# A change to a kernel

A Trainium2 kernel in raw Bass. Each change is traced through the code before it is run; then its result is given, and at the end why.

## The inputs

The reference program's inputs, by name, type and shape:

~~~text
x: float32 [16, 128, 128]
fside_Bx1x1024x16_0: float32 [16, 1, 128, 16]
cond_1024: float32 [16, 128]
L0_cond_W: float32 [128, 128]
L0_cond_fc_bias: float32 [128]
L0_ffn_W1: float32 [512, 128]
L0_ffn_b1: float32 [512]
L0_ffn_W2: float32 [128, 512]
L0_ffn_b2: float32 [128]
L1_cond_Wxz: float32 [128, 128]
L1_cond_bxz: float32 [128]
L1_cond_Whz: float32 [128, 128]
L1_cond_bhz: float32 [128]
L1_cond_Wxr: float32 [128, 128]
L1_cond_bxr: float32 [128]
L1_cond_Whr: float32 [128, 128]
L1_cond_bhr: float32 [128]
L1_cond_Wxh: float32 [128, 128]
L1_cond_bxh: float32 [128]
L1_cond_Whh: float32 [128, 128]
L1_cond_bhh: float32 [128]
L1_cond_Whq: float32 [128, 128]
L1_cond_bhq: float32 [128]
L1_ffn_router_w: float32 [32, 128]
L1_ffn_router_b: float32 [32]
L1_ffn_weights1: float32 [32, 128, 32]
L1_ffn_bias1: float32 [32, 32]
L1_ffn_weights2: float32 [32, 32, 128]
L1_ffn_bias2: float32 [32, 128]
~~~

## The kernel

This version passes the check below. Parts that the changes do not touch are left out, as marked.

~~~python
from contextlib import ExitStack
import numpy as np
import concourse.bass as bass
from concourse import mybir
F32 = mybir.dt.float32
BF16 = mybir.dt.bfloat16
F16 = mybir.dt.float16
U32 = mybir.dt.uint32
ALU = mybir.AluOpType
ACT = mybir.ActivationFunctionType
AX = mybir.AxisListType
B, T, C = 16, 128, 128
R = 16
FF = 4 * C
NF = FF // C
E, HE = 32, 32
NE = E * HE // 128
STEPS = 16
K = T // STEPS
N = STEPS * B
EPS = 1e-5
LOW_RANK_SCALE = 1.0 / (C * R)
OFF = 1e30
V_FC, V_COND, V_B1, V_B2, V_BHQ, V_E1 = 0, 1, 1 + B, 1 + B + NF, 2 + B + NF, 3 + B + NF
NV = V_E1 + NE
WXR, WXZ, WXH, WHR, WHZ, WHH, WHQ = range(7)
GATES = 3
def cols(k, n=N):
    return slice(k * n, (k + 1) * n) if isinstance(k, int) else bass.ds(k * n, n)
def build(nc, xT, vT, early, vectors, ffn, gru, gate_bias, consts, expand, router,
          w1, w2, bias1, bias2, outT):
    ctx = ExitStack()
    with ctx:
        def sb(name, shape, dt=F32):
            return ctx.enter_context(nc.sbuf_tensor(name, shape, dt))
        def bank(name):
            return ctx.enter_context(nc.psum_tensor(name, [128, 512], F32))
        def sem(name):
            return ctx.enter_context(nc.semaphore(name))
# ... lines 40 to 74 left out
        gru_lo = sb("gru_lo", [128, WHQ, C], F16)
        w1_hi = sb("w1_hi", [128, NE * 128], F16)
        w1_lo = sb("w1_lo", [128, NE * 128], F16)
        w2_hi = sb("w2_hi", [128, NE, C], F16)
        w2_lo = sb("w2_lo", [128, NE, C], F16)
        router_hi = sb("router_hi", [128, E], F16)
        router_lo = sb("router_lo", [128, E], F16)
        ident = sb("ident", [128, 128], BF16)
        expand_off = sb("expand_off", [E + 3, NE * 128], BF16)
        b1res = sb("b1res", [1, 2, NE * 128])
        b1part = sb("b1part", [1, 3, NE * 128], BF16)
# ... lines 86 to 96 left out
        y_sb = sb("y_sb", [128, N])
        y_hi = sb("y_hi", [128, N], F16)
        y_lo = sb("y_lo", [128, N], F16)
        lg = sb("lg", [128, 2, E])
        top = sb("top", [128, 2, 8])
        idx = sb("idx", [128, 2, 8], U32)
        pen = sb("pen", [128, 2, 96], BF16)
        penT = sb("penT", [E, N], BF16)
        maskT = sb("maskT", [96, N], BF16)
        res = sb("res", [128, 2, N])
# ... lines 107 to 128 left out
        ZH_bank = [bank("ZH0"), bank("ZH1")]
        F_bank = [bank("F0"), bank("F1")]
        O_bank = bank("O")
        L_bank = bank("L")
        vv_bank = [F_bank[0], F_bank[1], R_bank[0], R_bank[1]]
        pre_bank = [ZH_bank[0], ZH_bank[1], O_bank, L_bank]
        maskT_ps = L_bank[:, 320:320 + N // 2].bitcast(BF16)
        last_hid_bank = [R_bank[0], ZH_bank[0], F_bank[0], F_bank[1]]
        last_out_bank = [R_bank[1], ZH_bank[1]]
        x_in = [sem(f"x_in{i}") for i in range(4)]
# ... lines 139 to 152 left out
        whq_mm, y2_made, logit_mm, logits_made, top_made, idx_made, pen_made = (sem(n) for n in
            ("whq_mm", "y2_made", "logit_mm", "logits_made", "top_made", "idx_made", "pen_made"))
        turn_mm, masks_made, exp_hid_mm, exp_relu, exp_out_mm, res_made, out_sent = (sem(n) for n in
            ("turn_mm", "masks_made", "exp_hid_mm", "exp_relu", "exp_out_mm", "res_made", "out_sent"))
        r_mm, z_mm, cand_mm = sem("r_mm"), sem("z_mm"), sem("cand_mm")
        r_made, z_made, cand_made = sem("r_made"), sem("z_made"), sem("cand_made")
# ... lines 159 to 171 left out
        last_y_mm, last_y, last_y_hi, last_y_lo, last_logit_mm, last_logits, last_top, last_idx = (
            sem("last_" + n) for n in ("y_mm", "y", "y_hi", "y_lo", "logit_mm", "logits", "top", "idx"))
        last_pen, last_turn_mm, last_masks, last_hid_mm, last_hi, last_lo, last_out_mm, last_res, last_sent = (
            sem("last_" + n) for n in ("pen", "turn_mm", "masks", "hid_mm", "hi", "lo", "out_mm", "res", "sent"))
        block = ctx.enter_context(nc.Block())
        def hist_col(par, t):
            if t < 0:
                par, t = 1 - par, STEPS - 1
            return hist[:, par, t * B:(t + 1) * B]
        @block.sync
        def _(sp):
            sp.dma_start(v_sb[:], vT).then_inc(v_in, 16)
            for i in range(4):
                sp.dma_start(x_sb[:, 4 * i:4 * i + 4, :], xT[:, 4 * i:4 * i + 4, :]).then_inc(x_in[i], 16)
            sp.dma_start(router_sb[:], router).then_inc(router_in, 16)
            sp.dma_start(w2_sb[:], w2).then_inc(w2_in, 16)
            sp.dma_start(b2_sb[:], bias2).then_inc(b2_in, 16)
            sp.dma_start(b1_sb[:], bias1).then_inc(b1_in, 16)
            def store(f, par):
                sp.wait_ge(res_made, f + 1)
                sp.dma_start(outT[:, cols(f)], res[:, par, :]).then_inc(out_sent, 16)
                sp.wait_ge(out_sent, 16 * f + 16)
            for f in range(K - 1):
                store(f, f % 2)
                if f == 4:
                    sp.wait_ge(b1_step, 5 * NE * 128 // N)
                    for i in range(3):
                        sp.dma_start(expand_off[E + i:E + i + 1, :], b1part[:, i, :]).then_inc(b1_rows, 16)
            for h in range(2):
                sp.wait_ge(last_res, h + 1)
                sp.dma_start(outT[:, (K - 1) * N + h * 128:(K - 1) * N + (h + 1) * 128],
                             res[:, (K - 1) % 2, h * 128:(h + 1) * 128]).then_inc(last_sent, 16)
            sp.wait_ge(last_sent, 32)
        @block.gpsimd
        def _(pool):
# ... lines 207 to 209 left out
            nc.gpsimd.memset(ones3[:], 1.0).then_inc(ones_set, 1)
            def g_low(n):
                pool.wait_ge(g_hi_made, n)
                nc.gpsimd.tensor_tensor(g_lo[:, cols(n)], g[:, cols(n)], g_hi[:, cols(n)],
                                        ALU.subtract).then_inc(g_lo_made, 1)
            def x1_low(n):
                pool.wait_ge(x1_hi_made, n)
                nc.gpsimd.tensor_tensor(x1_lo[:], x1[:, cols(n)], x1_hi[:], ALU.subtract).then_inc(x1_lo_made, 1)
            def ffn_low(n, j):
                pool.wait_ge(ffn_hi, (n - 1) * NF + j + 1)
                nc.gpsimd.tensor_tensor(hid_lo[:, j, :], hid[:, j % 2, :], hid_hi[:, j, :],
                                        ALU.subtract).then_inc(ffn_lo, 1)
            def y_low(q):
                pool.wait_ge(y_hi_made, q + 1)
                nc.gpsimd.tensor_tensor(y_lo[:], y_sb[:], y_hi[:], ALU.subtract).then_inc(y_lo_made, 1)
            def expert_low(q, c):
                pool.wait_ge(exp_hi, q * NE + c + 1)
                nc.gpsimd.tensor_tensor(hid_lo[:, c % 4, :], hid[:, c % 2, :], hid_hi[:, c % 4, :],
                                        ALU.subtract).then_inc(exp_lo, 1)
            pool.wait_ge(gb_in, 16)
            pool.wait_ge(const_in, 16)
            flat = gb_sb[:].rearrange("p s g c -> p s (g c)")
            pick = const_sb[:, 224:227]
            t_t, t_s = nc.gpsimd.tensor_tensor, nc.gpsimd.tensor_scalar
            t_t(gsum[:], flat[:, 0, :], flat[:, 1, :], ALU.add).then_inc(gb_step, 1)
            pool.wait_ge(gb_step, 1)
            t_s(gpart[:, 0, :], gsum[:], 0.0, None, ALU.add).then_inc(gb_step, 1)
            pool.wait_ge(gb_step, 2)
            t_t(gres[:, 0, :], gsum[:], gpart[:, 0, :], ALU.subtract).then_inc(gb_step, 1)
            pool.wait_ge(gb_step, 3)
            t_s(gpart[:, 1, :], gres[:, 0, :], 0.0, None, ALU.add).then_inc(gb_step, 1)
            pool.wait_ge(gb_step, 4)
            t_t(gres[:, 1, :], gres[:, 0, :], gpart[:, 1, :], ALU.subtract).then_inc(gb_step, 1)
            t_s(gpick[:, 0, :], gpart[:, 0, :], pick[0:3, 0:1], None, ALU.mult).then_inc(gb_step, 1)
            t_s(gpick[:, 1, :], gpart[:, 1, :], pick[0:3, 1:2], None, ALU.mult).then_inc(gb_step, 1)
            pool.wait_ge(gb_step, 7)
            t_s(gpick[:, 2, :], gres[:, 1, :], pick[0:3, 2:3], None, ALU.mult).then_inc(gb_step, 1)
            t_t(gpick[:, 3, :], gpick[:, 0, :], gpick[:, 1, :], ALU.add).then_inc(gb_step, 1)
            pool.wait_ge(gb_step, 9)
            t_t(gbias3[:], gpick[:, 2, :], gpick[:, 3, :], ALU.add).then_inc(gb_step, 1)
            g_low(1)
            def chunk(k, first, experts, ffn, more_g):
                if ffn:
                    ffn_low(k + 1, 0)
                    ffn_low(k + 1, 1)
                if experts:
                    y_low(k - 1)
                if ffn:
                    for j in range(2, NF):
                        ffn_low(k + 1, j)
                    x1_low(k + 1)
                if more_g:
                    g_low(k + 2)
                if first:
                    for hi_made, full, hi, lo in ((w1_hi_made, w1_sb[:], w1_hi[:], w1_lo[:]),
                                                  (w2_hi_made, w2_sb[:], w2_hi[:], w2_lo[:]),
                                                  (router_hi_made, router_sb[:, 0, :], router_hi[:], router_lo[:])):
                        pool.wait_ge(hi_made, 1 if hi_made is router_hi_made else 2)
                        nc.gpsimd.tensor_tensor(lo, full, hi, ALU.subtract).then_inc(w_lo_made, 1)
                if experts:
                    for c in range(NE):
                        expert_low(k - 1, c)
            chunk(0, True, False, True, True)
            for k in range(1, K - 1):
                chunk(k, False, True, True, k + 2 < K)
            chunk(K - 1, False, True, False, False)
        @block.scalar
        def _(act):
            act.dma_start(wt_sb[:], early).then_inc(early_in, 16)
            act.dma_start(vec[:], vectors).then_inc(vec_in, 16)
            act.dma_start(ffn_sb[:], ffn).then_inc(ffn_in, 16)
            act.dma_start(gru_sb[:], gru).then_inc(gru_in, 16)
            act.dma_start(expand_sb[:], expand).then_inc(expand_in, 16)
            act.dma_start(w1_sb[:], w1).then_inc(w1_in, 16)
            def ffn_hidden_relu(n, j):
                act.wait_ge(ffn_hid_mm, n * NF + j + 1)
                if j >= 2:
                    if isinstance(n, int) and n == 0:
                        act.wait_ge(ffn0_out, j - 1)
                    else:
                        act.wait_ge(ffn_lo, (n - 1) * NF + j - 1)
                nc.scalar.activation(hid[:, j % 2, :], F_bank[j % 2][:, 0:N], ACT.Relu,
                                     bias=vec[:, V_B1 + j:V_B1 + j + 1]).then_inc(ffn_relu, 1)
            def y_evacuate(q):
                act.wait_ge(whq_mm, q + 1)
                nc.scalar.activation(y_sb[:], L_bank[:, 0:N], ACT.Identity,
                                     bias=vec[:, V_BHQ:V_BHQ + 1]).then_inc(y2_made, 1)
            def expert_relu(q, c):
                act.wait_ge(exp_hid_mm, q * NE + c + 1)
                if c >= 2:
                    act.wait_ge(exp_lo, q * NE + c - 1)
                nc.scalar.activation(hid[:, c % 2, :], F_bank[c % 2][:, 0:N], ACT.Relu,
                                     bias=vec[:, V_E1 + c:V_E1 + c + 1]).then_inc(exp_relu, 1)
            def last_y_evacuate(h):
                act.wait_ge(last_y_mm, h + 1)
                nc.scalar.activation(y_last[:, h, :], L_bank[:, 0:128], ACT.Identity,
                                     bias=vec[:, V_BHQ:V_BHQ + 1]).then_inc(last_y, 1)
            def last_relu(h, c):
                act.wait_ge(last_hid_mm, h * NE + c + 2)
                nc.scalar.activation(hid_last_hi[:, h, c:c + 2, :],
                                     last_hid_bank[c // 2][:, 0:256].rearrange("p (c n) -> p c n", c=2),
                                     ACT.Relu).then_inc(last_hi, 1)
            for i in range(4):
                act.wait_ge(pre_made, i + 1)
                nc.scalar.activation(g[:].rearrange("p (t b) -> p b t", b=B)[:, 4 * i:4 * i + 4, :],
                                     pre[:, i % 2, :, :], ACT.Gelu).then_inc(g_made, 1)
            for j in range(NF):
                ffn_hidden_relu(0, j)
            def gru_chunk(k, par, experts, ffn, last=False):
                for t in range(STEPS):
                    p = t % 2
                    act.wait_ge(r_mm, k * STEPS + t + 1)
                    nc.scalar.activation(r_sb[:, p, :], R_bank[par][:, t * B:(t + 1) * B],
                                         ACT.Sigmoid).then_inc(r_made, 1)
                    act.wait_ge(z_mm, k * STEPS + t + 1)
                    nc.scalar.activation(z_sb[:, p, :], ZH_bank[par][:, t * B:(t + 1) * B],
                                         ACT.Sigmoid).then_inc(z_made, 1)
                    if experts and t == 1:
                        y_evacuate(k - 1)
                    if last and t == 9:
                        last_y_evacuate(0)
                    act.wait_ge(cand_mm, k * STEPS + t + 1)
                    nc.scalar.activation(cand[:, p, :], ZH_bank[par][:, N + t * B:N + (t + 1) * B],
                                         ACT.Tanh).then_inc(cand_made, 1)
                    if ffn and t < NF:
                        ffn_hidden_relu(k + 1, t)
                    if experts and 7 <= t < 7 + NE:
                        expert_relu(k - 1, t - 7)
            gru_chunk(0, 0, False, True)
# ... lines 339 to 348 left out
        def _(dve):
            def x1_evacuate(n):
                if isinstance(n, int) and n == 0:
                    dve.wait_ge(ffn0_out, NF)
                else:
                    dve.wait_ge(ffn_out_mm, n)
                nc.vector.scalar_tensor_tensor(
                    out=x1[:, cols(n)].rearrange("p (t b) -> p t b", b=B),
                    in0=O_bank[:, 0:N].rearrange("p (t b) -> p t b", b=B),
                    scalar=vec[:, V_B2:V_B2 + 1],
                    in1=x_sb[:, :, cols(n, STEPS)].rearrange("p b t -> p t b"),
                    op0=ALU.add, op1=ALU.add).then_inc(x1_made, 1)
            def logits(q):
                dve.wait_ge(logit_mm, q + 1)
                nc.vector.tensor_tensor(
                    lg[:], L_bank[:, N:N + 2 * E].rearrange("p (i e) -> p i e", i=2),
                    router_sb[:, 1:2, :].broadcast_to([128, 2, E]), ALU.add).then_inc(logits_made, 1)
            def best_logit(q):
                dve.wait_ge(logits_made, q + 1)
                for i in range(2):
                    nc.vector.max(top[:, i, :], lg[:, i, :]).then_inc(top_made, 1)
            def best_expert(q):
                dve.wait_ge(top_made, 2 * q + 2)
                for i in range(2):
                    nc.vector.max_index(idx[:, i, :], top[:, i, :], lg[:, i, :]).then_inc(idx_made, 1)
            def penalties(q):
                dve.wait_ge(idx_made, 2 * q + 2)
                for i in range(2):
                    nc.vector.tensor_scalar(pen[:, i, :], const_sb[:, 128:224], idx[:, i, 0:1], 1.0,
                                            ALU.is_equal, ALU.subtract).then_inc(pen_made, 1)
            def masks(q):
                dve.wait_ge(turn_mm, q + 1)
                nc.vector.tensor_copy(penT[:], maskT_ps[0:E, :]).then_inc(masks_made, 1)
                nc.vector.tensor_scalar(maskT[:], maskT_ps[0:96, :], 1.0, None, ALU.add).then_inc(masks_made, 1)
            def finish(f, par):
                dve.wait_ge(exp_out_mm, f * NE + NE)
                if not isinstance(f, int) or f >= 2:
                    dve.wait_ge(out_sent, f * 16 - 16)
                nc.vector.scalar_tensor_tensor(out=res[:, par, :], in0=O_bank[:, 0:N], scalar=0.0,
                                               in1=x1[:, cols(f)], op0=ALU.max,
                                               op1=ALU.add).then_inc(res_made, 1)
            def g_high(n):
                nc.vector.tensor_copy(g_hi[:, cols(n)], g[:, cols(n)]).then_inc(g_hi_made, 1)
            def x1_high(n):
                dve.wait_ge(x1_made, n + 1)
                nc.vector.tensor_copy(x1_hi[:], x1[:, cols(n)]).then_inc(x1_hi_made, 1)
            def ffn_high(n, j):
                dve.wait_ge(ffn_relu, n * NF + j + 1)
                nc.vector.tensor_copy(hid_hi[:, j, :], hid[:, j % 2, :]).then_inc(ffn_hi, 1)
            def y_high(q):
                dve.wait_ge(y2_made, q + 1)
                nc.vector.tensor_copy(y_hi[:], y_sb[:]).then_inc(y_hi_made, 1)
            def expert_high(q, c):
                dve.wait_ge(exp_relu, q * NE + c + 1)
                if c >= 4:
                    dve.wait_ge(exp_out_mm, q * NE + c - 3)
                nc.vector.tensor_copy(hid_hi[:, c % 4, :], hid[:, c % 2, :]).then_inc(exp_hi, 1)
            def last_y_parts(h):
                dve.wait_ge(last_y, h + 1)
                nc.vector.tensor_copy(y_last_hi[:, h, :], y_last[:, h, :]).then_inc(last_y_hi, 1)
                dve.wait_ge(last_y_hi, h + 1)
                nc.vector.tensor_tensor(y_last_lo[:, h, :], y_last[:, h, :], y_last_hi[:, h, :],
                                        ALU.subtract).then_inc(last_y_lo, 1)
            def last_best_logit(h):
                dve.wait_ge(last_logit_mm, h + 1)
                nc.vector.tensor_tensor(lg_last[:, h, :], L_bank[:, N:N + E], router_sb[:, 1, :],
                                        ALU.add).then_inc(last_logits, 1)
                dve.wait_ge(last_logits, h + 1)
                nc.vector.max(top_last[:, h, :], lg_last[:, h, :]).then_inc(last_top, 1)
            def last_best_expert(h):
                dve.wait_ge(last_top, h + 1)
                nc.vector.max_index(idx_last[:, h, :], top_last[:, h, :], lg_last[:, h, :]).then_inc(last_idx, 1)
            def last_penalties(h):
                dve.wait_ge(last_idx, h + 1)
                nc.vector.tensor_scalar(pen_last[:, h, :], const_sb[:, 128:224], idx_last[:, h, 0:1], 1.0,
                                        ALU.is_equal, ALU.subtract).then_inc(last_pen, 1)
            def make_last_masks(h):
                dve.wait_ge(last_turn_mm, h + 1)
                nc.vector.tensor_copy(penT_last[0:E, h, :], maskT_ps[0:E, 0:128]).then_inc(last_masks, 1)
                nc.vector.tensor_scalar(maskT_last[:, h, :], maskT_ps[0:96, 0:128], 1.0, None,
                                        ALU.add).then_inc(last_masks, 1)
            def last_low(h, c):
                dve.wait_ge(last_hi, (h * NE + c) // 2 + 1)
                nc.vector.scalar_tensor_tensor(
                    out=hid_last_lo[:, h, c:c + 2, :],
                    in0=last_hid_bank[c // 2][:, 0:256].rearrange("p (c n) -> p c n", c=2), scalar=0.0,
                    in1=hid_last_hi[:, h, c:c + 2, :], op0=ALU.max, op1=ALU.subtract).then_inc(last_lo, 1)
            def last_finish(h):
                dve.wait_ge(last_out_mm, h + 1)
                if h == 0:
                    dve.wait_ge(out_sent, (K - 1) * 16 - 16)
                half = slice(h * 128, (h + 1) * 128)
                nc.vector.scalar_tensor_tensor(
                    out=res[:, (K - 1) % 2, half], in0=last_out_bank[h][:, 0:128], scalar=0.0,
                    in1=x1[:, (K - 1) * N + h * 128:(K - 1) * N + (h + 1) * 128],
                    op0=ALU.max, op1=ALU.add).then_inc(last_res, 1)
            dve.wait_ge(vec_in, 16)
            nc.vector.tensor_scalar(seq_bias[:], vec[:, V_COND:V_COND + B], vec[:, V_FC:V_FC + 1], None,
                                    ALU.add).then_inc(bias_made, 1)
            h0 = vec[:, V_COND:V_COND + B]
# ... lines 449 to 452 left out
            def effective_weights(i):
                dve.wait_ge(vv_mm, i + 1)
                nc.vector.scalar_tensor_tensor(
                    out=weff[:, 4 * i:4 * i + 4, :],
                    in0=vv_bank[i][:].rearrange("p (b c) -> p b c", b=4), scalar=LOW_RANK_SCALE,
                    in1=wt_sb[:].rearrange("p (o c) -> p o c", o=1).broadcast_to([128, 4, C]),
                    op0=ALU.mult, op1=ALU.add).then_inc(weff_made, 1)
            def pre_activations(i):
                dve.wait_ge(pre_mm, i + 1)
                if i >= 2:
                    dve.wait_ge(g_made, i - 1)
                nc.vector.tensor_tensor(
                    pre[:, i % 2, :, :], pre_bank[i][:].rearrange("p (b t) -> p b t", b=4),
                    seq_bias[:, 4 * i:4 * i + 4].rearrange("p (b o) -> p b o", o=1).broadcast_to([128, 4, T]),
                    ALU.add).then_inc(pre_made, 1)
            def below_threshold(w):
                nc.vector.tensor_scalar(below[:, w, :], ffn_sb[:, w, :], nthr[:, w:w + 1], None,
                                        ALU.is_lt).then_inc(below_made, 1)
            def ternary(w):
                dve.wait_ge(below_made, w + 1)
                nc.vector.scalar_tensor_tensor(out=wq[:, w, :], in0=ffn_sb[:, w, :], scalar=thr[:, w:w + 1],
                                               in1=below[:, w, :], op0=ALU.is_gt,
                                               op1=ALU.subtract).then_inc(wq_made, 1)
# ... lines 476 to 482 left out
            dve.wait_ge(gamma_mm, 1)
            nc.vector.tensor_scalar(gam[:], F_bank[0][:, 0:2], 1.0 / (FF * C), EPS,
                                    ALU.mult, ALU.add).then_inc(thr_step, 1)
            dve.wait_ge(thr_step, 1)
            nc.vector.tensor_scalar(thr[:], gam[:], 0.5, None, ALU.mult).then_inc(thr_step, 1)
            nc.vector.tensor_scalar(nthr[:], gam[:], -0.5, None, ALU.mult).then_inc(thr_step, 1)
            dve.wait_ge(thr_step, 3)
            dve.wait_ge(bias_made, 1)
# ... lines 491 to 508 left out
            def router_constants(t):
                if t == 1:
                    nc.vector.tensor_copy(ident[:], const_sb[:, 0:128]).then_inc(ident_made, 1)
                if t == 2:
                    dve.wait_ge(expand_in, 16)
                    nc.vector.tensor_scalar(expand_off[0:E, :], expand_sb[:], OFF, None, ALU.mult).then_inc(expand_made, 1)
                if t in (3, 5):
                    dve.wait_ge(w1_in, 16)
                    half = slice((t // 4) * 512, (t // 4 + 1) * 512)
                    nc.vector.tensor_copy(w1_hi[:, half], w1_sb[:, half]).then_inc(w1_hi_made, 1)
                if t in (8, 9):
                    dve.wait_ge(w2_in, 16)
                    half = slice((t - 8) * NE // 2, (t - 7) * NE // 2)
                    nc.vector.tensor_copy(w2_hi[:, half, :], w2_sb[:, half, :]).then_inc(w2_hi_made, 1)
                if t == 12:
                    nc.vector.memset(penT_last[E:E + 3, :, :], 1.0).then_inc(b1_ones, 1)
                if t == 6:
                    nc.vector.tensor_copy(router_hi[:], router_sb[:, 0, :]).then_inc(router_hi_made, 1)
                    dve.wait_ge(b2_in, 16)
                    nc.vector.tensor_copy(b2part[:, 0, :], b2_sb[:]).then_inc(b2_step, 1)
                if t == 7:
                    dve.wait_ge(b2_step, 1)
                    nc.vector.tensor_tensor(b2res[:, 0, :], b2_sb[:], b2part[:, 0, :], ALU.subtract).then_inc(b2_step, 1)
                if t == 10:
                    dve.wait_ge(b2_step, 2)
                    nc.vector.tensor_copy(b2part[:, 1, :], b2res[:, 0, :]).then_inc(b2_step, 1)
                if t == 11:
                    dve.wait_ge(b2_step, 3)
                    nc.vector.tensor_tensor(b2res[:, 1, :], b2res[:, 0, :], b2part[:, 1, :], ALU.subtract).then_inc(b2_step, 1)
                if t == 13:
                    dve.wait_ge(b2_step, 4)
                    nc.vector.tensor_copy(b2part[:, 2, :], b2res[:, 1, :]).then_inc(b2_step, 1)
                if t == 14:
                    dve.wait_ge(b2_step, 5)
                    for i in range(3):
                        rows = slice(32 * i, 32 * i + 32)
                        nc.vector.tensor_copy(bias2_3[rows, :], b2part[rows, i, :]).then_inc(b2_step, 1)
            def bias1_parts(quarter, i):
                at = slice(quarter * N, (quarter + 1) * N)
                if i == 0:
                    dve.wait_ge(b1_in, 16)
                else:
                    dve.wait_ge(b1_step, 5 * quarter + i)
                parts, rest = b1part[:, :, at], b1res[:, :, at]
                if i == 0:
                    ins = nc.vector.tensor_copy(parts[:, 0, :], b1_sb[:, at])
                if i == 1:
                    ins = nc.vector.tensor_tensor(rest[:, 0, :], b1_sb[:, at], parts[:, 0, :], ALU.subtract)
                if i == 2:
                    ins = nc.vector.tensor_copy(parts[:, 1, :], rest[:, 0, :])
                if i == 3:
                    ins = nc.vector.tensor_tensor(rest[:, 1, :], rest[:, 0, :], parts[:, 1, :], ALU.subtract)
                if i == 4:
                    ins = nc.vector.tensor_copy(parts[:, 2, :], rest[:, 1, :])
                ins.then_inc(b1_step, 1)
            def gru_chunk(k, par, first, experts, ffn, fin, more_g, last=False):
                for t in range(STEPS):
                    p, q = t % 2, (t + 1) % 2
                    h_old, h_new = hist_col(par, t - 1), hist_col(par, t)
                    step = k * STEPS + t
                    dve.wait_ge(h_made, step + 1)
                    dve.wait_ge(r_made, step + 1)
                    nc.vector.tensor_tensor(rh_p[:, p, 0, :], r_sb[:, p, :], h_old, ALU.mult).then_inc(rh_hi, 1)
                    nc.vector.tensor_tensor(rh[:, p, :], r_sb[:, p, :], h_old, ALU.mult).then_inc(rh_full, 1)
                    dve.wait_ge(rh_full, step + 1)
                    nc.vector.tensor_tensor(rh_p[:, p, 1, :], rh[:, p, :], rh_p[:, p, 0, :],
                                            ALU.subtract).then_inc(rh_lo, 1)
                    dve.wait_ge(z_made, step + 1)
                    nc.vector.tensor_tensor(zh_p[:, q, 0, :], z_sb[:, p, :], h_old, ALU.mult).then_inc(zh_hi, 1)
                    nc.vector.tensor_tensor(zh[:, q, :], z_sb[:, p, :], h_old, ALU.mult).then_inc(zh_full, 1)
                    nc.vector.tensor_scalar(keep[:, p, :], z_sb[:, p, :], -1.0, 1.0,
                                            ALU.mult, ALU.add).then_inc(keep_made, 1)
                    dve.wait_ge(zh_full, step + 1)
                    nc.vector.tensor_tensor(zh_p[:, q, 1, :], zh[:, q, :], zh_p[:, q, 0, :],
                                            ALU.subtract).then_inc(zh_lo, 1)
                    dve.wait_ge(keep_made, step + 1)
                    dve.wait_ge(cand_made, step + 1)
                    nc.vector.tensor_tensor(m_p[:, q, 0, :], keep[:, p, :], cand[:, p, :], ALU.mult).then_inc(m_hi, 1)
                    nc.vector.tensor_tensor(m[:, q, :], keep[:, p, :], cand[:, p, :], ALU.mult).then_inc(m_full, 1)
                    dve.wait_ge(m_full, step + 1)
                    nc.vector.tensor_tensor(m_p[:, q, 1, :], m[:, q, :], m_p[:, q, 0, :],
                                            ALU.subtract).then_inc(m_lo, 1)
                    nc.vector.tensor_tensor(h_new, zh[:, q, :], m[:, q, :], ALU.add).then_inc(h_made, 1)
                    if first:
                        router_constants(t)
                    if fin and t == 0:
                        finish(k - 2, par)
                    if ffn and t < NF:
                        ffn_high(k + 1, t)
                    if experts:
                        if t == 1:
                            y_high(k - 1)
                        if t == 3:
                            logits(k - 1)
                            best_logit(k - 1)
                        if t == 4:
                            best_expert(k - 1)
                        if t == 5:
                            penalties(k - 1)
                        if t == 6:
                            masks(k - 1)
                        if 7 <= t < 7 + NE:
                            expert_high(k - 1, t - 7)
                    if ffn and t == 4:
                        x1_evacuate(k + 1)
                    if ffn and t == 5:
                        x1_high(k + 1)
                    if more_g and t == 7:
                        g_high(k + 2)
                    if 1 <= k <= NE * 128 // N and 10 <= t < 15:
                        bias1_parts(k - 1, t - 10)
                    if last and t == 9:
                        last_y_parts(0)
                    if last and t == 11:
                        last_best_logit(0)
                    if last and t == 12:
                        last_best_expert(0)
                        last_penalties(0)
                    if last and t == 14:
                        make_last_masks(0)
            dve.wait_ge(router_in, 16)
            gru_chunk(0, 0, True, False, True, False, True)
            gru_chunk(1, 1, False, True, True, False, True)
            for k in range(2, K - 1):
                gru_chunk(k, k % 2, False, True, True, True, k + 2 < K)
            gru_chunk(K - 1, (K - 1) % 2, False, True, False, True, False, last=True)
            last_low(0, 0)
            last_y_parts(1)
            finish(K - 2, K % 2)
            last_low(0, 2)
            last_best_logit(1)
            last_best_expert(1)
            last_penalties(1)
            last_low(0, 4)
            last_low(0, 6)
            make_last_masks(1)
            for c in range(0, NE, 2):
                last_low(1, c)
                if c == 2:
                    last_finish(0)
            last_finish(1)
        @block.tensor
        def _(pe):
            mm = nc.tensor.matmul
            def three(out, w_hi, w_lo, a_hi, a_lo, stop, wait_lo=None, shared=False):
                mm(out, w_lo, a_hi, start=False, stop=False, skip_group_check=shared)
                mm(out, w_hi, a_hi, start=False, stop=False, skip_group_check=shared)
                if wait_lo:
                    pe.wait_ge(*wait_lo)
                return mm(out, w_hi, a_lo, start=False, stop=stop, skip_group_check=shared)
            def ffn_hidden(n, j):
                if j == 0:
                    pe.wait_ge(g_hi_made, n)
                    pe.wait_ge(g_lo_made, n)
                if j >= 2:
                    pe.wait_ge(ffn_relu, n * NF + j - 1)
                w = wq16[:, 0, j * 128:(j + 1) * 128]
                mm(F_bank[j % 2][:, 0:N], w, g_hi[:, cols(n)], start=True, stop=False)
                mm(F_bank[j % 2][:, 0:N], w, g_lo[:, cols(n)], start=False, stop=True).then_inc(ffn_hid_mm, 1)
            def ffn_out(n, j):
                w = wq16[:, 1, j * 128:(j + 1) * 128]
                pe.wait_ge(ffn_hi, (n - 1) * NF + j + 1)
                mm(O_bank[:, 0:N], w, hid_hi[:, j, :], start=(j == 0), stop=False)
                pe.wait_ge(ffn_lo, (n - 1) * NF + j + 1)
                i = mm(O_bank[:, 0:N], w, hid_lo[:, j, :], start=False, stop=(j == NF - 1))
                if j == NF - 1:
                    i.then_inc(ffn_out_mm, 1)
            def projection(par, gate):
                return [R_bank[par][:, 0:N], ZH_bank[par][:, 0:N], ZH_bank[par][:, N:2 * N]][gate]
            def project_bias(par, gate):
                mm(projection(par, gate), gbias3[:, gate * C:(gate + 1) * C], ones3[:], start=(gate < 2), stop=False,
                   skip_group_check=True)
            def project_first(gate):
                mm(projection(0, gate), gru_sb[:, WXR + gate, :], x1[:, cols(0)], start=False, stop=False,
                   skip_group_check=True)
            def project_high(n, par, gate):
                if gate == 0:
                    pe.wait_ge(x1_hi_made, n)
                mm(projection(par, gate), gru_lo[:, WXR + gate, :], x1_hi[:], start=False, stop=False,
                   skip_group_check=True)
                mm(projection(par, gate), gru_hi[:, WXR + gate, :], x1_hi[:], start=False, stop=False,
                   skip_group_check=True)
            def project_low(n, par, gate):
                if gate == 0:
                    pe.wait_ge(x1_lo_made, n)
                mm(projection(par, gate), gru_hi[:, WXR + gate, :], x1_lo[:], start=False, stop=False,
                   skip_group_check=True)
            def whq(q, par, half):
                at = slice(half * (N // 2), (half + 1) * (N // 2))
                i = mm(L_bank[:, at], gru_sb[:, WHQ, :], hist[:, par, at], start=True, stop=True)
                if half == 1:
                    i.then_inc(whq_mm, 1)
            def router_logits(q):
                pe.wait_ge(y_lo_made, q + 1)
                for i in range(2):
                    out, tok = L_bank[:, N + i * E:N + (i + 1) * E], slice(i * 128, (i + 1) * 128)
                    mm(out, y_lo[:, tok], router_hi[:], start=True, stop=False)
                    mm(out, y_hi[:, tok], router_hi[:], start=False, stop=False)
                    ins = mm(out, y_hi[:, tok], router_lo[:], start=False, stop=True)
                ins.then_inc(logit_mm, 1)
            def turn_masks(q):
                pe.wait_ge(pen_made, 2 * q + 2)
                for i in range(2):
                    ins = nc.tensor.transpose(maskT_ps[0:96, i * 128:(i + 1) * 128], pen[:, i, :], ident[:])
                ins.then_inc(turn_mm, 1)
            def expert_hidden(q, c):
                if c == 0:
                    pe.wait_ge(masks_made, 2 * q + 1)
                if c >= 2:
                    pe.wait_ge(exp_relu, q * NE + c - 1)
                mm(F_bank[c % 2][:, 0:N], expand_off[0:E, c * 128:(c + 1) * 128], penT[:], start=True, stop=False)
                block_c = slice(c * 128, (c + 1) * 128)
                three(F_bank[c % 2][:, 0:N], w1_hi[:, block_c], w1_lo[:, block_c], y_hi[:], y_lo[:],
                      True).then_inc(exp_hid_mm, 1)
            def expert_bias2(q):
                pe.wait_ge(masks_made, 2 * q + 2)
                mm(O_bank[:, 0:N], bias2_3[:], maskT[:], start=True, stop=False)
            def expert_out(q, c):
                pe.wait_ge(exp_hi, q * NE + c + 1)
                three(O_bank[:, 0:N], w2_hi[:, c, :], w2_lo[:, c, :], hid_hi[:, c % 4, :], hid_lo[:, c % 4, :],
                      c == NE - 1, (exp_lo, q * NE + c + 1)).then_inc(exp_out_mm, 1)
            def last_whq(h):
                mm(L_bank[:, 0:128], gru_sb[:, WHQ, :], hist[:, (K - 1) % 2, h * 128:(h + 1) * 128],
                   start=True, stop=True).then_inc(last_y_mm, 1)
            def last_router_logits(h):
                pe.wait_ge(last_y_lo, h + 1)
                out = L_bank[:, N:N + E]
                mm(out, y_last_lo[:, h, :], router_hi[:], start=True, stop=False)
                mm(out, y_last_hi[:, h, :], router_hi[:], start=False, stop=False)
                mm(out, y_last_hi[:, h, :], router_lo[:], start=False, stop=True).then_inc(last_logit_mm, 1)
            def last_turn_masks(h):
                pe.wait_ge(last_pen, h + 1)
                nc.tensor.transpose(maskT_ps[0:96, 0:128], pen_last[:, h, :], ident[:]).then_inc(last_turn_mm, 1)
            def last_hidden(h, c):
                if c == 0:
                    pe.wait_ge(last_masks, 2 * h + 2)
                if h == 1 and c % 2 == 0:
                    pe.wait_ge(last_lo, c // 2 + 1)
                out = last_hid_bank[c // 2][:, (c % 2) * 128:(c % 2 + 1) * 128]
                block_c = slice(c * 128, (c + 1) * 128)
                mm(out, expand_off[:, block_c], penT_last[:, h, :], start=True, stop=False)
                three(out, w1_hi[:, block_c], w1_lo[:, block_c], y_last_hi[:, h, :], y_last_lo[:, h, :],
                      True).then_inc(last_hid_mm, 1)
            def last_out(h, c):
                out = last_out_bank[h][:, 0:128]
                if c == 0:
                    mm(out, bias2_3[:], maskT_last[:, h, :], start=True, stop=False)
                if c % 2 == 0:
                    pe.wait_ge(last_lo, (h * NE + c) // 2 + 1)
                ins = three(out, w2_hi[:, c, :], w2_lo[:, c, :], hid_last_hi[:, h, c, :],
                            hid_last_lo[:, h, c, :], c == NE - 1)
                if c == NE - 1:
                    ins.then_inc(last_out_mm, 1)
            def product(out, gate, part, low=False):
                if not low:
                    mm(out, gru_lo[:, WHR + gate, :], part, start=False, stop=False, skip_group_check=True)
                return mm(out, gru_hi[:, WHR + gate, :], part, start=False, stop=low, skip_group_check=True)
            def low_rank(i):
                for b in range(4 * i, 4 * i + 4):
                    ins = mm(vv_bank[i][:, (b % 4) * C:(b % 4 + 1) * C], v_sb[:, b, :], v_sb[:, b, :],
                             start=True, stop=True)
                ins.then_inc(vv_mm, 1)
            def pre_product(i):
                pe.wait_ge(weff_made, i + 1)
                pe.wait_ge(x_in[i], 16)
                for b in range(4 * i, 4 * i + 4):
                    ins = mm(pre_bank[i][:, (b % 4) * T:(b % 4 + 1) * T], weff[:, b, :], x_sb[:, b, :],
                             start=True, stop=True)
                ins.then_inc(pre_mm, 1)
# ... lines 778 to 783 left out
            pe.wait_ge(ones_set, 2)
            mm(F_bank[0][:, 0:2], ones[:], asum[:], start=True, stop=True).then_inc(gamma_mm, 1)
            pre_product(1)
            low_rank(3)
# ... lines 788 to 791 left out
            def first_hidden(j):
                if j >= 2:
                    pe.wait_ge(ffn_relu, j - 1)
                mm(F_bank[j % 2][:, 0:N], wq[:, 0, j * 128:(j + 1) * 128], g[:, cols(0)],
                   start=True, stop=True).then_inc(ffn_hid_mm, 1)
            def first_out(j):
                pe.wait_ge(ffn_relu, j + 1)
                mm(O_bank[:, 0:N], wq[:, 1, j * 128:(j + 1) * 128], hid[:, j % 2, :],
                   start=(j == 0), stop=(j == NF - 1)).then_inc(ffn0_out, 1)
            first_hidden(0)
            first_hidden(1)
            for j in range(NF):
                first_out(j)
                if j + 2 < NF:
                    first_hidden(j + 2)
            pe.wait_ge(gru_in, 16)
            pe.wait_ge(gb_step, 10)
            pe.wait_ge(x1_made, 1)
            for gate in range(GATES):
                project_bias(0, gate)
                project_first(gate)
            pe.wait_ge(gru_lo_made, 1)
            pe.wait_ge(wq16_made, 1)
            def gru_chunk(k, par, first, experts, ffn, fin, last=False):
                for t in range(STEPS):
                    q = t % 2
                    step = k * STEPS + t
                    at = slice(t * B, (t + 1) * B)
                    r_out, z_out = R_bank[par][:, at], ZH_bank[par][:, at]
                    if not (first and t == 0):
                        pe.wait_ge(zh_lo, step)
                        product(r_out, 0, zh_p[:, q, 0, :])
                        product(r_out, 0, zh_p[:, q, 1, :], low=True)
                    pe.wait_ge(m_hi, step + 1)
                    product(r_out, 0, m_p[:, q, 0, :])
                    if not (first and t == 0):
                        product(z_out, 1, zh_p[:, q, 0, :])
                        product(z_out, 1, zh_p[:, q, 1, :], low=True)
                    product(z_out, 1, m_p[:, q, 0, :])
                    pe.wait_ge(m_lo, step + 1)
                    product(r_out, 0, m_p[:, q, 1, :], low=True).then_inc(r_mm, 1)
                    product(z_out, 1, m_p[:, q, 1, :], low=True).then_inc(z_mm, 1)
                    if ffn and t < NF:
                        ffn_hidden(k + 1, t)
                    if experts and t == 0:
                        whq(k - 1, 1 - par, 0)
                    if experts and t == 3:
                        router_logits(k - 1)
                    if ffn and t == 4:
                        for gate in range(GATES):
                            project_bias(1 - par, gate)
                    if experts and t == 6:
                        turn_masks(k - 1)
                    if ffn and t == 6:
                        project_high(k + 1, 1 - par, 0)
                    if experts and 7 <= t < 7 + NE:
                        expert_hidden(k - 1, t - 7)
                    if ffn and t == 15:
                        project_high(k + 1, 1 - par, 2)
                        project_low(k + 1, 1 - par, 2)
                    if last and t == 11:
                        last_router_logits(0)
                    if last and t == 14:
                        last_turn_masks(0)
                    if last and t == 15:
                        last_hidden(0, 0)
                        last_hidden(0, 1)
                    pe.wait_ge(z_made, step + 1)
                    pe.wait_ge(rh_hi, step + 1)
                    c_out = ZH_bank[par][:, N + t * B:N + (t + 1) * B]
                    product(c_out, 2, rh_p[:, q, 0, :])
                    pe.wait_ge(rh_lo, step + 1)
                    product(c_out, 2, rh_p[:, q, 1, :], low=True).then_inc(cand_mm, 1)
                    if experts and t == 0:
                        whq(k - 1, 1 - par, 1)
                    if fin and t == 1:
                        pe.wait_ge(res_made, k - 1)
                    if ffn and 1 <= t < 1 + NF:
                        ffn_out(k + 1, t - 1)
                    if ffn and t == 6:
                        project_low(k + 1, 1 - par, 0)
                        project_high(k + 1, 1 - par, 1)
                    if ffn and t == 7:
                        project_low(k + 1, 1 - par, 1)
                    if experts and t == 7:
                        expert_bias2(k - 1)
                    if experts and 8 <= t < 8 + NE:
                        expert_out(k - 1, t - 8)
                    if last and t == 8:
                        last_whq(0)
            gru_chunk(0, 0, True, False, True, False)
            for s, n in ((ident_made, 1), (expand_made, 1), (w_lo_made, 3), (b2_step, 8)):
                pe.wait_ge(s, n)
            gru_chunk(1, 1, False, True, True, False)
            for k in range(2, K - 1):
                gru_chunk(k, k % 2, False, True, True, True)
            pe.wait_ge(b1_rows, 48)
            pe.wait_ge(b1_ones, 1)
            gru_chunk(K - 1, (K - 1) % 2, False, True, False, True, last=True)
            pe.wait_ge(h_made, K * STEPS + 1)
            last_whq(1)
            for c in range(2, 6):
                last_hidden(0, c)
            last_router_logits(1)
            last_hidden(0, 6)
# ... lines 897 to 910 left out
def kernel(x, fside_Bx1x1024x16_0, cond_1024, L0_cond_W, L0_cond_fc_bias, L0_ffn_W1, L0_ffn_b1,
# ... lines 912 to 918 left out
    f32 = np.float32
    rows = [a(L0_cond_fc_bias)[None], a(cond_1024), a(L0_ffn_b1).reshape(NF, 128), a(L0_ffn_b2)[None],
            a(L1_cond_bhq)[None], a(L1_ffn_bias1).reshape(NE, 128)]
    arrays = {
        "xT": a(x).transpose(2, 0, 1),
        "vT": a(fside_Bx1x1024x16_0)[:, 0].transpose(2, 0, 1),
        "early": a(L0_cond_W).T,
        "vectors": np.concatenate(rows, 0).T,
        "ffn": np.stack([a(L0_ffn_W1).T, a(L0_ffn_W2).T.reshape(NF, 128, C).transpose(1, 0, 2).reshape(128, FF)], 1),
        "gru": np.stack([a(w).T for w in (L1_cond_Wxr, L1_cond_Wxz, L1_cond_Wxh, L1_cond_Whr,
                                          L1_cond_Whz, L1_cond_Whh, L1_cond_Whq)], 1),
        "gate_bias": np.stack([np.stack([np.stack([a(L1_cond_bxr), a(L1_cond_bxz), a(L1_cond_bxh)]),
                                         np.stack([a(L1_cond_bhr), a(L1_cond_bhz), a(L1_cond_bhh)])])] * 3),
        "consts": np.concatenate([np.eye(128, dtype=f32), np.tile(np.arange(E, dtype=f32), (128, 3)),
# ... lines 933 to 942 left out
    args = [nc.dram_tensor(n, v.shape, mybir.dt.from_np(v.dtype), kind="ExternalInput").ap()
            for n, v in arrays.items()]
    out = nc.dram_tensor("outT", (C, T * B), F32, kind="ExternalOutput").ap()
    build(nc, *args, out)
    r = run_bass_kernel_spmd(nc, [arrays], core_ids=[0])
    return np.ascontiguousarray(a(r.results[0]["outT"]).reshape(C, T, B).transpose(2, 1, 0))
~~~

## The check

Each version is built for the chip and then run in the instruction-level simulator with its race detector on. The run must end, and the outputs must be finite and agree with the reference within bounds. A version can fail by a data race, a semaphore race, a deadlock, NaN or inf, wrong values, a read of memory that it has not written, or a refusal by the build. The simulator fills memory that was never written with NaN and refuses most reads of bytes that still belong to an earlier tile. The race detector takes semaphore waits and drains, with what follows from them, as order. Queue order serves between TensorE's matmuls and transposes, except in the row-tile case below; on another engine it does not order a compute instruction's write after an earlier compute instruction's read, whatever the distance. It also counts as data races, when nothing orders them, two engines on one PSUM bank and 32-partition quadrant, reads included; two matmuls from different row tiles of one tiling mode into one bank and quadrant; and two Pool instructions in which different Q7 cores both read or both write the same 16 partitions, the cores being counted from each operand's start partition. A wait on an engine's compute instruction covers its earlier compute instructions. Most reads of SBUF or PSUM bytes last written under another tensor's name are refused, padding included.

## Change 1, to the kernel above

~~~diff
--- before.py
+++ after.py
@@ -258,7 +258,7 @@
                     for j in range(2, NF):
                         ffn_low(k + 1, j)
                     x1_low(k + 1)
-                if more_g:
+                if more_g and first:
                     g_low(k + 2)
                 if first:
                     for hi_made, full, hi, lo in ((w1_hi_made, w1_sb[:], w1_hi[:], w1_lo[:]),
@@ -269,6 +269,8 @@
                 if experts:
                     for c in range(NE):
                         expert_low(k - 1, c)
+                        if more_g and c == 2:
+                            g_low(k + 2)
             chunk(0, True, False, True, True)
             for k in range(1, K - 1):
                 chunk(k, False, True, True, k + 2 < K)
@@ -593,13 +595,16 @@
                         router_constants(t)
                     if fin and t == 0:
                         finish(k - 2, par)
+                    if experts and t == 3:
+                        logits(k - 1)
                     if ffn and t < NF:
                         ffn_high(k + 1, t)
+                    if ffn and t == 5:
+                        x1_high(k + 1)
                     if experts:
                         if t == 1:
                             y_high(k - 1)
                         if t == 3:
-                            logits(k - 1)
                             best_logit(k - 1)
                         if t == 4:
                             best_expert(k - 1)
@@ -611,9 +616,7 @@
                             expert_high(k - 1, t - 7)
                     if ffn and t == 4:
                         x1_evacuate(k + 1)
-                    if ffn and t == 5:
-                        x1_high(k + 1)
-                    if more_g and t == 7:
+                    if more_g and t == 9:
                         g_high(k + 2)
                     if 1 <= k <= NE * 128 // N and 10 <= t < 15:
                         bias1_parts(k - 1, t - 10)
@@ -650,12 +653,12 @@
         @block.tensor
         def _(pe):
             mm = nc.tensor.matmul
-            def three(out, w_hi, w_lo, a_hi, a_lo, stop, wait_lo=None, shared=False):
-                mm(out, w_lo, a_hi, start=False, stop=False, skip_group_check=shared)
-                mm(out, w_hi, a_hi, start=False, stop=False, skip_group_check=shared)
+            def three(out, w_hi, w_lo, a_hi, a_lo, stop, wait_lo=None, start=False):
+                mm(out, w_lo, a_hi, start=start, stop=False)
+                mm(out, w_hi, a_hi, start=False, stop=False)
                 if wait_lo:
                     pe.wait_ge(*wait_lo)
-                return mm(out, w_hi, a_lo, start=False, stop=stop, skip_group_check=shared)
+                return mm(out, w_hi, a_lo, start=False, stop=stop)
             def ffn_hidden(n, j):
                 if j == 0:
                     pe.wait_ge(g_hi_made, n)
@@ -712,14 +715,14 @@
                     ins = nc.tensor.transpose(maskT_ps[0:96, i * 128:(i + 1) * 128], pen[:, i, :], ident[:])
                 ins.then_inc(turn_mm, 1)
             def expert_hidden(q, c):
+                if c >= 2:
+                    pe.wait_ge(exp_relu, q * NE + c - 1)
+                block_c = slice(c * 128, (c + 1) * 128)
+                three(F_bank[c % 2][:, 0:N], w1_hi[:, block_c], w1_lo[:, block_c], y_hi[:], y_lo[:], False, start=True)
                 if c == 0:
                     pe.wait_ge(masks_made, 2 * q + 1)
-                if c >= 2:
-                    pe.wait_ge(exp_relu, q * NE + c - 1)
-                mm(F_bank[c % 2][:, 0:N], expand_off[0:E, c * 128:(c + 1) * 128], penT[:], start=True, stop=False)
-                block_c = slice(c * 128, (c + 1) * 128)
-                three(F_bank[c % 2][:, 0:N], w1_hi[:, block_c], w1_lo[:, block_c], y_hi[:], y_lo[:],
-                      True).then_inc(exp_hid_mm, 1)
+                mm(F_bank[c % 2][:, 0:N], expand_off[0:E, block_c], penT[:], start=False,
+                   stop=True).then_inc(exp_hid_mm, 1)
             def expert_bias2(q):
                 pe.wait_ge(masks_made, 2 * q + 2)
                 mm(O_bank[:, 0:N], bias2_3[:], maskT[:], start=True, stop=False)
@@ -840,10 +843,10 @@
                     if ffn and t == 4:
                         for gate in range(GATES):
                             project_bias(1 - par, gate)
+                    if ffn and t == 6:
+                        project_high(k + 1, 1 - par, 0)
                     if experts and t == 6:
                         turn_masks(k - 1)
-                    if ffn and t == 6:
-                        project_high(k + 1, 1 - par, 0)
                     if experts and 7 <= t < 7 + NE:
                         expert_hidden(k - 1, t - 7)
                     if ffn and t == 15:
~~~

### Trace

1. The diff in order:
 - Pool `chunk`: `g_low(k + 2)` stays after `x1_low` only when `first`. Otherwise it runs after `expert_low(k - 1, 2)`. It touches g, g_hi, g_lo, g_hi_made and g_lo_made.
 - DVE `gru_chunk`: `logits` (L_bank, lg) moves ahead of `ffn_high` at t=3. `x1_high` (x1_hi) moves ahead of `penalties` at t=5. `g_high` moves from t=7 to t=9.
 - `three`: `shared` is dropped and `start` is added.
 - `expert_hidden`: the three w1 products come first with start=True. The masks_made wait follows, then the penT product with stop=True and the exp_hid_mm increment (F_bank[c%2]).
 - PE t=6: `project_high(k + 1, 1 - par, 0)` now precedes `turn_masks`.

2. g_low counts. K = 128/16 = 8. Pool chunk 0 has first and more_g true, so g_low(2) runs. Chunks 1 to 5 have `k + 2 < K` and experts true, so g_low(3) to g_low(7) run at c == 2. Chunks 6 and 7 run none. On DVE, g_high(k+2) runs in chunks 0 to 5. With n=1 made earlier, both counters reach 7. PE chunk k waits for `g_hi_made` and `g_lo_made` at k+1, so chunk 6 waits for 7. The numbers match.

3. Can Pool block on g_high and starve the experts? In chunk 1 Pool completes expert_low(0,2) and then waits for g_hi_made >= 3. DVE reaches g_high(3) at t=9, just after expert_high(0,2). The t=9 recurrence needs cand_mm of t=9. Before that PE does expert_hidden(0,2), which waits for exp_relu >= 1. The expert_out(0,0) at t=8 needs exp_lo >= 1. At t=9 after cand PE runs expert_out(0,1), needing exp_lo >= 2. All of these precede Pool's g_low. ACT's relu c=2 needs exp_lo >= 1. Relu c=4 needs exp_lo 3, which is the c=2 product before g_low. Nothing before DVE t=9 needs expert_low c=3, so no cycle forms. In chunk 0 Pool waits at g_low(2) until t=9, and only afterwards makes the w_lo parts. PE asks for w_lo_made 3 only after chunk 0, and the recurrence does not use Pool. Chunk 5 follows the chunk 1 pattern.

4. Are g_hi and g_lo written while being read? Each n has its own columns: `g_lo[:, cols(n)]` for n=k+2 is disjoint from the n=k+1 columns read by ffn_hidden in the same chunk. Readers wait for both counters. g_low reads g_hi only after g_hi_made >= n. Pool operands all start at partition 0, so each core stays on its own 16. This place is sound.

5. logits ahead of ffn_high at t=3. Does router_logits need ffn_high(k+1,3)? PE at t=3 runs ffn_hidden(k+1,3), which waits for ffn_relu >= n·4+2 (relu of j=1, done by ACT at t=1), then router_logits, which waits for y_lo_made. Pool reaches y_low after ffn_low 0 and 1, whose ffn_hi increments come from DVE t=0 and t=1. y_high is at t=1, and y2_made comes from ACT t=1 after both whq halves of PE t=0. The PE waits in between are ffn_out j=0 at t=1 and j=1 at t=2. None needs ffn_high j=3. On PE, ffn_high(3) is needed first by ffn_out(3) at t=4, after DVE t=3 ends. No deadlock. lg's last earlier readers are the max_index pair of the previous chunk, closed by `idx_made` in penalties. In L_bank, logit_mm orders PE, and y_evacuate is behind y_lo_made. The next PE writer there is turn_masks, which waits for pen_made, downstream of logits.

6. x1_high at t=5. It waits for x1_made >= k+2. x1_evacuate(0) gave 1 and x1_evacuate(k+1) at t=4 gives k+2, so the wait is already served by an earlier trip. The old x1_hi contents were read by PE project_high gate 2 at t=15 of the previous chunk, before that step's cand_mm. DVE has passed the cand_made that follows it. Pool's x1_low read of the old x1_hi is covered through x1_lo_made, PE project_low and cand_mm. Then x1_low overwrites x1_lo only after x1_hi_made, hence after the same chain.

7. PE swap at t=6. project_high gate 0 needs x1_hi_made >= k+1, supplied at DVE t=5. turn_masks needs pen_made, also at DVE t=5, after x1_high. DVE issues neither behind a t=6 product. The targets are R_bank[1-par] and L_bank, which are different banks. The R_bank[1-par] accumulation still follows its t=4 project_bias. With ffn false in chunk 7 only turn_masks runs.

8. expert_hidden loses the masks wait in front of its F_bank write. Did that wait protect F_bank[0] at c=0 or F_bank[1] at c=1? In a chunk with ffn, the last ACT readers are relu j=2 and j=3. PE ran ffn_out(k+1,2) at t=3 with `ffn_hi` at count 3 and ffn_out(k+1,3) at t=4 with count 4. ffn_hi increments follow ffn_relu, so both reads finished before t=7. In chunk 7, with no ffn, the last readers are relu c=6 and c=7 of the previous chunk. expert_out waited for exp_hi of those at t=14 and t=15, again after exp_relu. For c >= 2 the exp_relu wait remains in front: at c=2 it asks for q·8+1, the relu of bank 0.

9. Inputs of the early products. y_lo was awaited in router_logits. y_hi precedes it through y_hi_made and Pool. w1_hi and w1_lo stand behind w_lo_made >= 3. penT is read only by the last product, after `masks_made >= 2q+1` at c=0; later c follow that wait in program order.

10. Overwriting penT, y_hi and y_lo in the next chunk. The exp_hid_mm increment sits on the penT product, the last of the four. ACT's relu waits for it, DVE's expert_high waits for the relu, so DVE's next y_high and masks follow every read. Pool's y_low follows y_hi_made. This also closes.

11. Accumulation and row tiles. start=True is on the w1_lo product, which clears the bits of bank F over all four quadrants and writes columns 0 to 255. The next three add, since the Trainium skill's PSUM page says a matmul without first_mm adds where the bit is set. F_bank holds no other open group. The penT product has K=32 and now follows K=128 products. It starts at partition 0; a 32-row tile and the full array are different tiling modes, so the rule about two row tiles of one mode is not met, and the earlier order also alternated the two sizes in this bank (c=2's K=32 product after c=0's K=128 ones). Adding it last remains a PE-to-PE accumulation with matching output shape.

12. Values. pen is 0 for the chosen expert and -1 otherwise. Chosen rows get h + 0 and others get h - 1e30, which Relu turns to 0. Nothing overflows, and no 0·inf arises. Addition order changes only rounding.

13. Callers of `three`: expert_out passes stop and wait_lo by position, which still match. last_hidden and last_out pass only stop and keep start=False after their own start=True product. No printed caller uses `shared`. Part of the tail is left out, and no guess is made there.

14. Weighing. No step produced a cycle, an unordered pair or a missing writer. The riskiest new access is the early start=True write to F_bank[0] before masks_made. It is closed by `pe.wait_ge(ffn_hi, (n - 1) * NF + j + 1)` in ffn_out, and by the exp_hi wait of expert_out for the last chunk. The forecast is that the version passes.

Verdict before the run: it passes the check (chance of passing: 91 in 100).

### Result

The version passed the check.

## Why change 1 passed

A near version deadlocked:

~~~text
DeadlockException: Deadlock detected!
simulate(): machine quiescent with 61 timeline(s) still parked — deadlock:
  core 0 I-148: parked on SemWait { wait: SyncWait { sync_type: semaphore, id: 176, ant_name: Some("g_hi_made"), wait_mode: sem_ge_imm, wait_value: Some(3), wait_reg: None }, receive_overhead_ns: 35 }
  core 0 I-1985: parked on SemWait { wait: SyncWait { sync_type: semaphore, id: 154, ant_name: Some("r_made"), wait_mode: sem_ge_imm, wait_value: Some(26), wait_reg: None }, receive_overhead_ns: 7 }
[cut]
~~~

From that version to this one:

~~~diff
--- before.py
+++ after.py
@@ -259,5 +259,5 @@
                         ffn_low(k + 1, j)
                     x1_low(k + 1)
-                if more_g:
+                if more_g and first:
                     g_low(k + 2)
                 if first:
@@ -270,4 +270,6 @@
                     for c in range(NE):
                         expert_low(k - 1, c)
+                        if more_g and c == 2:
+                            g_low(k + 2)
             chunk(0, True, False, True, True)
             for k in range(1, K - 1):
~~~

The place that could most easily have broken is the Pool queue in chunk 1. Pool must reach `expert_low(0, 0)` before it waits for `g_high(3)`, which DVE issues only at the end of t=9 (`if more_g and t == 9:`).

The near version kept `g_low(k + 2)` straight after `x1_low(k + 1)`, ahead of all expert_low calls. Its message shows a wait parked on `g_hi_made` >= 3. By the code this is Pool's `pool.wait_ge(g_hi_made, n)` with n=3. It then issues no exp_lo increment. PE at t=8 runs `expert_out(k - 1, t - 8)`, whose last product waits for `exp_lo` >= 1. PE stops there and never issues the t=9 products that give `r_mm` 26. ACT therefore never gives `r_made` 26. The second parked wait is `r_made` >= 26, which is DVE's wait at step 16 + 9 = 25. DVE stands in front of `g_high(3)`, so the cycle closes.

Here `if more_g and first:` and `if more_g and c == 2:` put the wait after three exp_lo increments. DVE's path to `g_high(3)` needs only exp_lo 1: through PE's t=8 `expert_out`, and through ACT's relu c=2, which DVE's `expert_high(0, 2)` at t=9 waits for. Chunk 0 keeps the early call, but it has no experts, so its recurrence does not need Pool's later work. The deciding rule comes from the code: each queue issues in program order, so a wait blocks everything behind it.

The trace in hindsight. The forecast was right. Step 3 decided it: it traced Pool's wait for g_hi_made 3 against the exp_lo needs of t=8 and t=9, the cycle that the near version's run shows.

Step 8: "`ffn_hi` at count 3" and "count 4" are false. Experts run with ffn only from chunk 1, where n=2 gives (2 - 1)·4 + 3 = 7 and then 8. The ordering it claims still holds.

Step 5: "The PE waits in between are ffn_out j=0 at t=1 and j=1 at t=2" is incomplete. From chunk 2 there is also `pe.wait_ge(res_made, k - 1)` at t=1, met by `finish` at DVE t=0, besides the recurrence and `ffn_hidden` waits.

The pass settles the step 11 doubt about K=32 after K=128 for the checker only; the chip was not run.

To carry over. When a producer moves later in one engine's step loop, find every in-order queue that waits for it and check that no work behind that wait is needed for the producer's step to be reached.
